# A change to a kernel

A Trainium2 kernel in raw Bass. Each change is traced through the code before it is run; then its result is given, and at the end why.

## The inputs

From the reference program:

~~~python
kernel_name = 'mk_decoder_preln_d1_seqx_r8_6ad89b'
~~~

The reference program's inputs, by name, type and shape:

~~~text
x: float32 [16, 128, 256]
ctx_2048: float32 [16, 128, 256]
L0_attn_q_a_w: float32 [256, 192]
L0_attn_q_a_ln_w: float32 [192]
L0_attn_q_b_w: float32 [192, 6144]
L0_attn_kv_a_w: float32 [256, 128]
L0_attn_kv_a_ln_w: float32 [64]
L0_attn_kv_b_w: float32 [64, 8192]
L0_attn_o_w: float32 [4096, 256]
L0_xattn_time_decay: float32 [256]
L0_xattn_time_first: float32 [256]
L0_ffn_Wr: float32 [256, 8]
L0_ffn_Wg: float32 [8, 256, 176]
L0_ffn_Wu: float32 [8, 256, 176]
L0_ffn_Wd: float32 [8, 176, 256]
L0_ffn_Sg: float32 [256, 704]
L0_ffn_Su: float32 [256, 704]
L0_ffn_Sd: float32 [704, 256]
L0_ffn_Wsg: float32 [256, 1]
~~~

## The kernel

This version passes the check below. Parts that the changes do not touch are left out, as marked.

~~~python
import concourse.bass as bass
from concourse import mybir
from contextlib import ExitStack
import numpy as np
F32 = mybir.dt.float32
F32R = mybir.dt.float32r
BF16 = mybir.dt.bfloat16
I32 = mybir.dt.int32
ALU = mybir.AluOpType
ACT = mybir.ActivationFunctionType
AX = mybir.AxisListType
B, S, D = 16, 128, 256
TOK = B * S
KT = D // 128
CH = 512
NCH = TOK // CH
# ... lines 17 to 24 left out
E, TOPK, FE, FS = 8, 2, 176, 704
# ... lines 26 to 31 left out
WT = 256
WB = WT // S
# ... lines 34 to 40 left out
PE_END_SLOTS = {1: (2,), 8: (13,)}
DVE_MID_SLOTS = {1: (1,), 8: (12,)}
DVE_SLOTS = {0: (0,), 1: (2,), 2: (3, 4), 3: (6,), 4: (7, 8), 5: (9,), 6: (10,), 7: (11,), 8: (13,), 9: (14,), 10: (15,)}
ACT_SLOTS = {1: (0,), 2: (3,), 3: (5,), 8: (11,), 9: (13,), 10: (14,), 13: (16,)}
POOL_SLOTS = {1: (1,), 2: (3,), 3: (6,), 5: (8, 9), 8: (12,), 9: (14,)}
WAVE_STARTS = (11, 21)
MCOL = 128 + 2 * QR2 + KVLR + 2 * DR
VCOL = KVLR + D
LEAD = 6
MW_SLOTS = (19, 21, 25, 27)
WO_SLOTS = (1, 5)
Y_SLOTS = (1, 2)
FCOL = 2 * KT * 128 + D
STAGES = 2
FTS = -(-FS // 128)
TILES = NCH * FTS
PIECES = FTS + 2 * E
EARLY = 4
NW = TOK // WT
RW = D + 2
NT = TOK * TOPK // 128 + E - 1
HT = TOK * E // 128
RING = 6
# ... lines 64 to 70 stand in the diff
DVE_HALF = {0: (0,), 1: (1,), 2: (2,), 3: (3, 4), 4: (6,), 5: (7, 8), 6: (9,), 7: (10,), 8: (11,), 9: (12,),
            10: (13,), 11: (14,), 12: (15,), 14: (18,)}
ACT_HALF = {0: (0,), 2: (3,), 4: (5,), 8: (11,), 10: (13,), 11: (14,), 13: (16, 17)}
POOL_HALF = {1: (1,), 3: (3,), 4: (6,), 6: (8, 9), 9: (12,), 11: (14,), 15: (19,)}
PE_TAILS = {0: ((0, 17), (0, 18)), 1: ((1, 16), (1, 17)), 3: ((1, 18),)}
DVE_TAILS = {1: ((0, 18),), 4: ((1, 18),)}
ACT_TAILS = {0: ((0, 17),), 2: ((1, 16),), 4: ((1, 17),)}
POOL_TAILS = {2: ((0, 19),), 6: ((1, 19),)}
def fws(f):
    return min(128, FS - 128 * f)
def arrivals(n):
    return 16 * sum(3 if m < FTS else 2 if m < FTS + E else 1 for m in range(n % STAGES, n + 1, STAGES))
def half_parts(table, tails, h):
    begun = [(w, h - 8 * (w - WAVES)) for w in range(WAVES, NW)]
    return ([(w, part) for w, at in begun if 0 <= at < 8 for part in table.get(at, ())],
            list(tails.get(h, ())) + [(w, part) for w, at in begun if at >= 8 for part in table.get(at, ())])
def wave_parts(slots, k):
    return [(w, part) for w in range(WAVES) for part in slots.get(k - WAVE_STARTS[w], ())]
class Linked:
    def __init__(self, eng, sem):
        self.eng, self.sem, self.made = eng, sem, 0
    def link(self, result):
        result.then_inc(self.sem, 1)
        self.made += 1
        self.eng.wait_ge(self.sem, self.made)
def decoder_program(nc, xT_d, ctx_d, td_d, tf_d, qaw_d, qaln_d, kvw_d, kvln_d, head_d, wr_d,
                    wgu_d, wd_d, rope_d, mask_d, ident_d, low_d, sel_d, out_d):
    stack = ExitStack()
    with stack:
        def sem(name):
            return stack.enter_context(nc.semaphore(name))
        def sb(ctx, name, shape, dt=F32):
            return ctx.enter_context(nc.sbuf_tensor(name, shape, dt))
        x = sb(stack, "x", [128, KT, TOK])
        ident = sb(stack, "ident", [128, 128])
        mean_w = sb(stack, "mean_w", [128, 128])
        power = sb(stack, "power", [128, 3 * BC])
        td = sb(stack, "td", [128, KT])
        tf = sb(stack, "tf", [128, KT])
        wr = sb(stack, "wr", [128, KT, NR])
# ... lines 111 to 117 stand in the diff
        rinv = [sb(stack, f"rinv{i}", [128, WB]) for i in range(2)]
        lg = sb(stack, "lg", [128, WB, NR])
        pr = sb(stack, "pr", [128, WB, E])
        rt = sb(stack, "rt", [128, 2, WB])
        rank = sb(stack, "rank", [128, WB, E])
        chosen = sb(stack, "chosen", [128, 2, WB, TOPK, E])
        picked = sb(stack, "picked", [128, 2, WB, E], BF16)
        counts = sb(stack, "counts", [128, B + 1, E], BF16)
        place = sb(stack, "place", [128, WB, E])
        placed = sb(stack, "placed", [128, WB, TOPK])
        pos = sb(stack, "pos", [128, B, TOPK], I32)
        wts = sb(stack, "wts", [128, B, TOPK])
        sig = sb(stack, "sig", [128, B])
        earlier = sb(stack, "earlier", [128, S], BF16)
        ones = sb(stack, "ones", [128, 128], BF16)
        ci = sb(stack, "ci", [128, NCONST], I32)
        cf = sb(stack, "cf", [128, NCONST])
        hrow = sb(stack, "hrow", [128, WB, TOPK, RW])
        tots = sb(stack, "tots", [128, 4, E])
        tabi = sb(stack, "tabi", [128, 2, NT], I32)
        after = ExitStack()
        rows = sb(after, "rows", [128, RING, RW])
        hTh = sb(after, "hTh", [128, 2, D], F32R)
        hTl = sb(after, "hTl", [128, 2, D], F32R)
        gated = sb(after, "gated", [128, 2, FE])
        acts = sb(after, "acts", [128, 2, 256])
# ... lines 144 to 149 stand in the diff
        kp, pp, e1b, e2b, g, aa, bb = (sb(stack, n, [128, SEGS, SEG]) for n in
                                       ("kp", "pp", "e1b", "e2b", "g", "aa", "bb"))
        e1, e2 = (sb(stack, n, [128, SEGS, S]) for n in ("e1", "e2"))
        att = ExitStack()
        maskb = sb(att, "maskb", [128, S], BF16)
        identb = sb(att, "identb", [128, 128], BF16)
        meanl_w = sb(att, "meanl_w", [128, 2])
        epsr = sb(att, "epsr", [128, 3 * BC])
        rope = sb(att, "rope", [128, 4, S])
        ka = sb(att, "ka", [128, TOK])
        ckv = sb(att, "ckv", [128, B, KVLR])
        qa = sb(att, "qa", [128, 2, HG, CH])
        qt = sb(att, "qt", [128, 2, CH])
        qs = sb(att, "qs", [128, 2, CH])
        nmax = sb(att, "nmax", [128, 2, HG])
        rsum = sb(att, "rsum", [128, 2, HG])
        pinv = sb(att, "pinv", [128, 2, HG])
        p = sb(att, "p", [128, 2, HG, S])
        pT = sb(att, "pT", [128, 2, HG, S])
        woh = sb(att, "woh", [128, 2 * NP, D], F32R)
        wol = sb(att, "wol", [128, 2 * NP, D], F32R)
        first_use = ExitStack()
        raw_m1 = sb(first_use, "raw_m1", [128, HG, MCOL])
# ... lines 173 to 175 left out
        qn1h = sb(att, "qn1h", [128, TOK], F32R)
        qn1l = sb(att, "qn1l", [128, TOK], F32R)
        qn2 = sb(att, "qn2", [128, TOK], F32R)
# ... lines 179 to 195 left out
        LATE = 16 + 128 + 2 + 3 * BC + 4 * S + TOK + B * KVLR + 2 * HG * CH + 4 * CH + 6 * HG + 4 * HG * S + 4 * NP * D + 4 * NP * CH
        QUERY = 3 * TOK + 4 * HB * 128
# ... lines 198 to 207 left out
        sb(ffn, "pad_late", [128, LATE - 4 * E * KT * FE - 2 * KT * CH - 6 * CH - 2 * FCOL])
        ed = sb(ffn, "ed", [128, E, 2, 2, D], F32R)
        wfh[4] = sb(ffn, "wfh4", [128, FCOL], F32R)
        wfl[4] = sb(ffn, "wfl4", [128, FCOL], F32R)
        sb(ffn, "pad_query", [128, QUERY - 4 * E * D - 2 * FCOL])
        hh[0] = sb(ffn, "hh0", [128, KT, CH], F32R)
        hl[0] = sb(ffn, "hl0", [128, KT, CH], F32R)
        sgs = sb(ffn, "sgs", [128, 2, CH])
        stage = sb(ffn, "stage", [128, STAGES, FCOL])
        combine = ExitStack()
        ysr = sb(combine, "ysr", [128, 2, TOPK, BC, D])
        combine.close()
        for f in range(EARLY):
            wfh[f] = sb(ffn, f"wfh{f}", [128, FCOL], F32R)
            wfl[f] = sb(ffn, f"wfl{f}", [128, FCOL], F32R)
        ffn.close()
        x_in = [sem(f"x_in{t}") for t in range(NCH)]
        ident_in, w_in, const_in, raw_m_in, raw_v_in, v_in, fill_in, out_done = (sem(n) for n in (
            "ident_in", "w_in", "const_in", "raw_m_in", "raw_v_in", "v_in", "fill_in", "out_done"))
        qs_in = [sem("qs_in0"), sem("qs_in1")]
        stage_in = [sem(f"stage_in{i}") for i in range(STAGES)]
        rows_in = [sem(f"rows_in{i}") for i in range(RING)]
# ... lines 230 to 236 stand in the diff
            sem(n) for n in ("pmean_done", "pxc_done", "psq_done", "pvar_done", "pstat_set", "prinv_set",
                             "lvar_done", "lstat_set", "lrinv_set", "pr_done",
                             "pxn_done", "qproj_done", "kproj_done", "qsquares_set", "ksquares_set", "raw_set",
                             "qr_done", "qn_set", "kr_done", "ckn_set", "keys_set", "ckvT_done", "ckv_set"))
        prep_chain = sem("prep_chain")
        mw_done, mwh_set, mwl_set, rot_set, wo_done, woh_set, wol_set = (sem(n) for n in (
            "mw_done", "mwh_set", "mwl_set", "rot_set", "wo_done", "woh_set", "wol_set"))
        qp_done, qcos_set, qt_set, q_set = (sem(n) for n in (
            "qp_done", "qcos_set", "qt_set", "q_set"))
        s_done, max_done, p_done, pinv_set, scaled, pT_done, pT_set, pv_done, oTh_set, oTl_set = (
            sem(n) for n in ("s_done", "max_done", "p_done", "pinv_set", "scaled", "pT_done", "pT_set", "pv_done",
                             "oTh_set", "oTl_set"))
        y_done, y_added = sem("y_done"), sem("y_added")
        piece_h, piece_l = sem("piece_h"), sem("piece_l")
        decay_exp, wkv_ready = sem("decay_exp"), sem("wkv_ready")
        mean_done, xc_done, sq_done, var_done, stat_set, rinv_set, r_done, xn_done = (sem(n) for n in (
            "mean_done", "xc_done", "sq_done", "var_done", "stat_set", "rinv_set", "r_done", "xn_done"))
        (kp_set, ww_set, pp_set, qmax_set, d1_set, d2_set, d3_set, d4_set, e1b_set, e2b_set, e1_set, e2_set, g_set, states_set, e2v_set,
         e1a_set, n_set, wkv_done) = (
            sem(n) for n in ("kp_set", "ww_set", "pp_set", "qmax_set", "d1_set", "d2_set", "d3_set", "d4_set", "e1b_set", "e2b_set", "e1_set",
                             "e2_set", "g_set", "states_set", "e2v_set", "e1a_set", "n_set", "wkv_done"))
        hh_set, hl_set, logit_done, lmax_set, lexp_set, cw_set, sg_done, sg_set = (sem(n) for n in (
            "hh_set", "hl_set", "logit_done", "lmax_set", "lexp_set", "cw_set", "sg_done", "sg_set"))
        tr_done, hrow_set, cnt_done, meta_set, table_set = (sem(n) for n in (
            "tr_done", "hrow_set", "cnt_done", "meta_set", "table_set"))
        gate_done, up_done, silu_done, mix_done, acth_set, actl_set, down_done, z_added = [
            sem(n) for n in ("gate_done", "up_done", "silu_done", "mix_done", "acth_set", "actl_set", "down_done",
                             "z_added")]
        (rT_done, hTh_set, hTl_set, gu_done, gated_set, acts_set, aT_done, ah_set, al_set, dn_done, yrow_set, comb_done,
         comb_added) = [
            sem(n) for n in ("rT_done", "hTh_set", "hTl_set", "gu_done", "gated_set", "acts_set", "aT_done", "ah_set",
                             "al_set", "dn_done", "yrow_set", "comb_done", "comb_added")]
        wave_chain = sem("wave_chain")
# ... lines 270 to 275 left out
        def toks(t):
            return bass.ds(t * CH, CH)
# ... lines 278 to 283 left out
        def wtoks(w):
            return bass.ds(w * WT, WT)
        def held(a, w):
            return a[w // WAVES % 2][:, :, bass.ds(w % WAVES * WT, WT)]
# ... lines 288 to 304 left out
        def split_of(n):
# ... lines 306 to 311 left out
            return whole[:, 0, :], whole[:, 1, :], 2 * D
# ... lines 313 to 319 left out
        def _(sp):
# ... lines 321 to 346 left out
            def load_piece(n):
# ... lines 348 to 363 left out
                else:
                    first = FE * (n - FTS - E)
                    sp.dma_start(dst[:, 0:2 * D].rearrange("p (k n) -> p k n", k=2),
                                 wd_d[first:first + 256, :].rearrange("(k p) n -> p k n", k=2)).then_inc(arrived, 16)
            def fill_scratch(j):
                lo, hi = FILL * j, min(FILL * j + FILL, HT + 1)
                sp.dma_start(hs_d.rearrange("(n p) c -> p n c", p=128)[:, lo:hi, :],
                             hrow[:, 0, 0, :].unsqueeze(1).to_broadcast([128, hi - lo, RW])).then_inc(fill_in, 16)
# ... lines 372 to 379 left out
            for gi in range(NB):
# ... lines 381 to 385 left out
                for k in range(BQ):
                    if BQ <= BQ * gi + k < BQ + FILLS:
                        if BQ * gi + k == BQ:
                            sp.wait_ge(fill_set, 1)
# ... lines 390 to 408 left out
                    if last and k == WAVE_STARTS[0] + 8:
                        sp.wait_ge(wkv_done, 1)
                        load_v_wave(1)
            sp.wait_ge(wkv_done, WAVES)
            load_v_wave(WAVES)
            for slot in range(HALF_SLOTS // 2):
                if FTS + slot < PIECES:
                    load_piece(FTS + slot)
                if slot % 4 == 3 and WAVES + slot // 4 + 1 < NW:
                    w = WAVES + slot // 4 + 1
                    sp.wait_ge(wkv_done, w)
                    load_v_wave(w)
            sp.wait_ge(table_set, 1)
            sp.wait_ge(scattered, 16 * WB * TOPK * NW)
            for i in range(NT):
                tile = sp.value_load(tabi[0:1, 0, i:i + 1], min_val=0, max_val=HT)
                now(sp, y_out[i % RING], 16 * (i // RING))
                sp.dma_start(rows[:, i % RING, :], hs_d.rearrange("(n p) c -> n p c", p=128)[bass.ds(tile, 1), :, :]
                             .rearrange("a p c -> (a p) c")).then_inc(rows_in[i % RING], 16)
            for j in range(RING):
                sp.wait_ge(y_out[j], 16 * len(range(j, NT, RING)))
            for c in range(NCH + 1):
                if c < NCH:
                    now(sp, comb_done, c - 1)
                    for k in range(TOPK):
                        sp.dma_start(ysr[:, c % 2, k, :, :], ys_d[TOK * k + CH * c:TOK * k + CH * c + CH, :]
                                     .rearrange("(b p) n -> p b n", p=128)).then_inc(ys_in[c % 2], 16)
                if c:
                    sp.wait_ge(comb_added, KT * c)
                    sp.dma_start(out_d[:, :, toks(c - 1)], x[:, :, toks(c - 1)]).then_inc(out_done, 16)
            sp.wait_ge(out_done, 16 * NCH)
        @block.gpsimd
        def _(pool):
            pool.memset(mean_w[:, :], 1.0 / D)
            pool.memset(power[:, :], -0.5)
            pool.memset(meanl_w[:, 0:1], 1.0 / QLR)
            pool.memset(meanl_w[:, 1:2], 1.0 / KVLR)
            pool.memset(epsr[:, 0:BC], LN_EPS)
            pool.memset(epsr[:, BC:], RMS_EPS)
# ... lines 448 to 460 stand in the diff
            raise_power(NORM_COLS, pstat_set, prinv_set, 0)
            for u in range(NCH + 1):
                if u:
                    raise_power(LATENT_COLS, lstat_set, lrinv_set, u - 1)
                if u + 1 < NCH:
                    raise_power(NORM_COLS, pstat_set, prinv_set, u + 1)
            def rot_parts(made, i, src=raw_m):
                pool.wait_ge(mwh_set, made + 1)
                pool.tensor_tensor(mwl[:, heads(i), :, KVLR:], rotated(src, i), mwh[:, heads(i), :, KVLR:].bitcast(F32),
                                   ALU.subtract).then_inc(rot_set, 1)
            def take_sine(job, m, turn):
                pool.wait_ge(qs_in[m % 2], 32 * turn)
                pool.wait_ge(qcos_set, job + 1)
                query = qa[:, m // HG % 2, m % HG, :]
                pool.tensor_tensor(query, query, qs[:, m % 2, :], ALU.subtract).then_inc(q_set, 1)
            def scale_probs(n, m):
                pool.wait_ge(pinv_set, n + 1)
                pool.tensor_tensor(p[:, m % 2, :, :], p[:, m % 2, :, :],
                                   pinv[:, m % 2, :].unsqueeze(2).to_broadcast([128, HG, S]), ALU.mult
                                   ).then_inc(scaled, 1)
            for i in range(HG):
                rot_parts(i, i, raw_m if i < 2 else raw_m1)
            for job in range(LEAD - 1):
# ... lines 484 to 487 left out
            def pool_part(w, part):
                if part in (1, 12):
                    inverse_deviation(w, part // 12)
                elif part == 3:
                    before, after = pp[:, :, 0:S], pp[:, :, 1:]
                    pool.wait_ge(pp_set, w + 1)
                    pool.tensor_tensor(e1b[:, :, 1:], before, after, ALU.subtract).then_inc(d1_set, 1)
                    pool.tensor_tensor(e2b[:, :, 1:], kp[:, :, 1:], after, ALU.subtract).then_inc(d2_set, 1)
# ... lines 496 to 513 left out
                elif part == 19:
                    pool.wait_ge(hrow_set, w + 1)
                    pool.wait_ge(meta_set, w + 1)
                    for b in range(WB):
                        for k in range(TOPK):
                            pool.indirect_dma_start(
                                hs_d, bass.IndirectOffsetOnAxis(pos[:, WB * w + b, k:k + 1], 0), hrow[:, b, k, :],
                                None, bounds_check=HT * 128 - 1, oob_is_err=True).then_inc(scattered, 16)
# ... lines 522 to 529 left out
                    if lead < BQ or not last:
                        take_sine(BQ * gi + lead, lead, BQ // 2 * gi + lead // 2 + 1)
                    if k - 1 in MW_SLOTS and not last:
                        i = MW_SLOTS.index(k - 1)
                        rot_parts(4 * gi + 4 + i, i)
                    if last:
                        if k % 2 == 0 and 1 <= k // 2 <= EARLY:
                            low_piece(k // 2 - 1)
                        if k == BQ - 3:
                            low_piece(EARLY)
                        for w, part in wave_parts(POOL_SLOTS, k):
                            pool_part(w, part)
            over_groups(pool, pool_group)
            for h in range(HALF_SLOTS):
                slot = h // 2
                for part in sum(half_parts(POOL_HALF, POOL_TAILS, h), []):
                    pool_part(*part)
                if h % 2:
                    if slot in TILE_SLOTS:
                        t = TILE_SLOTS.index(slot)
                        w = fws(t % FTS)
                        pool.wait_ge(acth_set, t + 1)
                        pool.tensor_tensor(actl[0:w, t % 2, :], act_s[0:w, t % 2, :], f32(acth[0:w, t % 2, :]),
# ... lines 553 to 563 stand in the diff
            link = linked.link
            def mw_low(made, i, src=bank(ABSORB_BANK)):
                dve.wait_ge(mwh_set, made + 1)
                dve.tensor_tensor(mwl[:, heads(i), :, 0:KVLR],
                                  src[:, 0:4 * KVLR].rearrange("p (h a c) -> p h a c", h=2, a=2),
                                  mwh[:, heads(i), :, 0:KVLR].bitcast(F32), ALU.subtract).then_inc(mwl_set, 1)
            def center_chunk(t):
                dve.wait_ge(pmean_done, t + 1)
                now(dve, kproj_done, t - 1)
                dve.tensor_tensor(xc[:, t % 2, :, :], x[:, :, toks(t)], over_k(bank(NORM_BANK)), ALU.subtract
                                  ).then_inc(pxc_done, 1)
            def query_latent(t):
                dve.wait_ge(raw_set, t + 1)
                dve.wait_ge(qr_done, t + 1)
                r = bank(RQ_BANK)
                dve.scalar_tensor_tensor(pt1[:, :], raw[:, t % 2, 0, :], lnw[:, 0:1], r, ALU.mult, ALU.mult)
                link(dve.scalar_tensor_tensor(pt2[:, :], raw[:, t % 2, 1, :], lnw[:, 1:2], r, ALU.mult, ALU.mult))
                dve.tensor_copy(qn1h[:, toks(t)], pt1[:, :])
                link(dve.tensor_copy(qn2[:, toks(t)], pt2[:, :]))
                dve.tensor_tensor(qn1l[:, toks(t)], pt1[:, :], f32(qn1h[:, toks(t)]), ALU.subtract)
                low_rows = qn2[QR2:, toks(t)]
                link(dve.tensor_tensor(low_rows, pt2[QR2:, :], f32(low_rows), ALU.subtract))
                dve.sem_inc(qn_set, 1)
# ... lines 587 to 598 left out
            def statistic(src, cols, ready, done, t):
                dve.wait_ge(ready, t + 1)
                dve.tensor_tensor(pstat[:, cols], src[:, cols], epsr[:, cols], ALU.add).then_inc(done, 1)
            def norm_chunk(t):
                statistic(bank(NORM_BANK), NORM_COLS, pvar_done, pstat_set, t)
                dve.wait_ge(pr_done, t + 1)
                dve.tensor_tensor(xc[:, t % 2, :, :], xc[:, t % 2, :, :], over_k(bank(NORM_BANK)), ALU.mult
                                  ).then_inc(pxn_done, 1)
            center_chunk(0)
            norm_chunk(0)
            for u in range(NCH + 1):
                if u:
                    statistic(bank(LSTAT_BANK), LATENT_COLS, lvar_done, lstat_set, u - 1)
                if u == NCH:
                    for i in range(HG):
                        mw_low(i, i, bank(P_BANK + i))
                if u:
                    dve.wait_ge(w_in, 16 * 5)
                if u + 1 < NCH:
                    center_chunk(u + 1)
                    norm_chunk(u + 1)
                if u:
                    query_latent(u - 1)
# ... lines 622 to 628 stand in the diff
            link(dve.tensor_scalar(td[:, :], td[:, :], -1.0, None, ALU.mult))
            link(dve.memset(wdec[:, :, :], 0.0))
            for k in range(KT):
                real = wdec[:, WB * k:WB * (k + 1), 1:]
                dve.tensor_scalar(real, real, td[:, k:k + 1], None, ALU.add)
            dve.memset(wdec[:, :, 0:1], NEG)
            dve.memset(kp[:, :, 0:1], NEG)
            dve.memset(e1b[:, :, 0:1], 0.0)
            dve.memset(e2b[:, :, 0:1], 0.0)
            link(dve.memset(g[:, :, 0:1], 0.0))
            dve.sem_inc(wkv_ready, 1)
            def wo_low(gi, h):
                dve.wait_ge(woh_set, 2 * gi + h + 1)
                dve.tensor_tensor(wol[:, NP * h:NP * h + NP, :].rearrange("p a n -> p (a n)"), bank(ABSORB_BANK),
                                  f32(woh[:, NP * h:NP * h + NP, :]).rearrange("p a n -> p (a n)"), ALU.subtract
                                  ).then_inc(wol_set, 1)
            def take_query(job, m, turn):
                par = m // HG % 2
                dve.wait_ge(qp_done, job + 1)
                now(dve, s_done, HG * (m // HG) - HG + job - m)
                dve.tensor_tensor(by_b(qa[:, par, m % HG, :]), by_b(bank(Q_BANK)), over_b(rope[:, 0, :]), ALU.mult
                                  ).then_inc(qcos_set, 1)
                now(dve, qs_in[m % 2], 32 * turn)
# ... lines 652 to 675 left out
            wave = Linked(dve, wave_chain)
# ... lines 677 to 711 left out
            def denominator_state(w):
                dve.wait_ge(e1b_set, w + 1)
                dve.wait_ge(e2b_set, w + 1)
                wave.link(dve.tensor_tensor_scan(flat(bb), flat(e1b), flat(e2b), 0.0, ALU.mult, ALU.add))
# ... lines 716 to 718 left out
            def denominator(w):
# ... lines 720 to 722 left out
                wave.link(dve.tensor_tensor(qq, e1[:, :, :], bb[:, :, 0:S], ALU.mult))
                wave.link(dve.tensor_tensor(qq, qq, e2[:, :, :], ALU.add))
            def add_wkv(w):
                qq = quotient(w)
                dve.wait_ge(n_set, w + 1)
                wave.link(dve.tensor_tensor(qq, g[:, :, 1:], qq, ALU.mult))
# ... lines 729 to 731 left out
                last.then_inc(wkv_done, 1)
            def logits(w):
                dve.wait_ge(logit_done, w + 1)
                wave.link(dve.tensor_copy(lg[:, :, :],
                                          choice_bank(w)[:, 0:WB * NR].rearrange("p (b e) -> p b e", e=NR)))
                wave.link(dve.tensor_reduce(rt[:, 0, :], lg[:, :, 0:E], AX.X, ALU.max))
                dve.tensor_tensor(pr[:, :, :], lg[:, :, 0:E], over_e(rt[:, 0, :]), ALU.subtract).then_inc(lmax_set, 1)
            def choose(w):
                dve.wait_ge(lexp_set, w + 1)
                wave.link(dve.tensor_reduce(rt[:, 1, :], pr[:, :, :], AX.X, ALU.add))
                wave.link(dve.reciprocal(rt[:, 1, :], rt[:, 1, :]))
                wave.link(dve.tensor_tensor(pr[:, :, :], pr[:, :, :], over_e(rt[:, 1, :]), ALU.mult))
                gt, eq = (sqw[w % 2][:, k, 0:WB * E * E].rearrange("p (b i j) -> p b i j", b=WB, i=E) for k in range(2))
                weighed = sqw[w % 2][:, 1, 0:WB * TOPK * E].rearrange("p (b k e) -> p b k e", b=WB, k=TOPK)
# ... lines 746 to 748 left out
                wave.link(dve.tensor_tensor(eq, other, own, ALU.is_equal))
                wave.link(dve.tensor_tensor(eq, eq, low[:, :, :].unsqueeze(1).to_broadcast([128, WB, E, E]), ALU.mult))
                wave.link(dve.tensor_tensor(gt, gt, eq, ALU.add))
                dve.tensor_scalar(rt[:, 0, :], lg[:, :, E], 1.0, None, ALU.add)
                wave.link(dve.tensor_reduce(rank[:, :, :], gt, AX.X, ALU.add))
                dve.reciprocal(sig[:, WB * w:WB * w + WB], rt[:, 0, :])
                dve.tensor_scalar(picked[:, w % 2, :, :], rank[:, :, :], TOPK - 0.5, None, ALU.is_lt)
                wave.link(dve.tensor_tensor(chosen[:, w % 2, :, :, :],
                                            rank[:, :, :].unsqueeze(2).to_broadcast([128, WB, TOPK, E]),
                                            cf[:, 111:111 + TOPK].unsqueeze(1).unsqueeze(3)
                                            .to_broadcast([128, WB, TOPK, E]), ALU.is_equal))
                dve.tensor_tensor(weighed, chosen[:, w % 2, :, :, :],
                                  pr[:, :, :].unsqueeze(2).to_broadcast([128, WB, TOPK, E]), ALU.mult)
                wave.link(dve.tensor_tensor(counts[:, WB * w + 1, :], counts[:, WB * w, :], picked[:, w % 2, 0, :], ALU.add))
                dve.tensor_reduce(wts[:, WB * w:WB * w + WB, :], weighed, AX.X, ALU.add)
                dve.tensor_tensor(counts[:, WB * w + 2, :], counts[:, WB * w + 1, :], picked[:, w % 2, 1, :], ALU.add
                                  ).then_inc(cw_set, 1)
            def row_places(w):
                weighed = chosen[:, w % 2, :, :, :]
                dve.wait_ge(cnt_done, w + 1)
                wave.link(dve.tensor_tensor(place[:, :, :], bank(C_BANK)[:, 0:WB * E].rearrange("p (b e) -> p b e", e=E),
                                            cf[:, 87:87 + E].unsqueeze(1).to_broadcast([128, WB, E]), ALU.add))
                wave.link(dve.tensor_tensor(weighed, weighed,
                                            place[:, :, :].unsqueeze(2).to_broadcast([128, WB, TOPK, E]), ALU.mult))
                wave.link(dve.tensor_reduce(placed[:, :, :], weighed, AX.X, ALU.add))
                if w == 0:
# ... lines 775 to 781 stand in the diff
                def over_tiles(ap):
                    return ap.unsqueeze(1).to_broadcast([128, NT, E])
                def span(a):
                    return a[:, :, :].rearrange("p a b -> p (a b)")[:, 0:NT * E].rearrange("p (t e) -> p t e", e=E)
                tabf = sqw[1][:, 1, 128:128 + 2 * NT].rearrange("p (i t) -> p i t", i=2)
                dve.wait_ge(hl_set, NW)
                dve.wait_ge(tr_done, NW)
                needed, before, upto, shift = (tots[:, i, :] for i in range(4))
                at = cf[:, 32:32 + NT].unsqueeze(2).to_broadcast([128, NT, E])
                above = span(sqw[0])
                within, value = span(xw[0]), span(xw[1])
                many = sqw[1][:, 0, 0:E * 16].rearrange("p (e j) -> p e j", e=E)
                pairs = sqw[1][:, 1, 0:E * E].rearrange("p (e j) -> p e j", e=E)
                wave.link(dve.tensor_tensor(many, bank(C_BANK)[:, WB * E:WB * E + E].unsqueeze(2).to_broadcast([128, E, 16]),
                                            cf[:, 71:87].unsqueeze(1).to_broadcast([128, E, 16]), ALU.is_gt))
                wave.link(dve.tensor_reduce(needed, many, AX.X, ALU.add))
                wave.link(dve.tensor_tensor(pairs, low[:, :, :], needed.unsqueeze(1).to_broadcast([128, E, E]), ALU.mult))
                wave.link(dve.tensor_reduce(before, pairs, AX.X, ALU.add))
                dve.tensor_tensor(above, at, over_tiles(before), ALU.is_ge)
                dve.tensor_tensor(shift, cf[:, 95:95 + E], before, ALU.subtract)
                wave.link(dve.tensor_tensor(upto, before, needed, ALU.add))
                dve.tensor_tensor(value, at, over_tiles(shift), ALU.add)
                wave.link(dve.tensor_tensor(within, at, over_tiles(upto), ALU.is_lt))
                wave.link(dve.tensor_tensor(within, within, above, ALU.mult))
                dve.tensor_tensor(value, value, within, ALU.mult)
                wave.link(dve.tensor_tensor(above, within, over_tiles(cf[:, 103:103 + E]), ALU.mult))
                dve.tensor_reduce(tabf[:, 0, :], value, AX.X, ALU.add)
                wave.link(dve.tensor_reduce(tabf[:, 1, :], above, AX.X, ALU.add))
                wave.link(dve.tensor_scalar(tabf[:, 0, :], tabf[:, 0, :], float(HT), None, ALU.add))
                dve.tensor_copy(tabi[:, :, :], tabf).then_inc(table_set, 1)
            def dve_part(w, part):
                qq = quotient(w)
                if part in (0, 11):
                    center(w, part // 11)
                elif part in (1, 12):
                    variance(w, part // 12)
                elif part == 2:
                    running_maximum(w)
                elif part == 3:
                    output_maximum(w)
                elif part == 4:
                    dve.tensor_tensor(e2[:, :, :], e2[:, :, :], qq, ALU.subtract).then_inc(d4_set, 1)
                elif part == 6:
                    denominator_state(w)
                    denominator(w)
                elif part == 8:
                    numerator_state(w)
                elif part in (7, 9):
                    rows = qq[:, WB * (part // 9):WB * (part // 9 + 1), :]
                    wave.link(dve.reciprocal(rows, rows))
                elif part == 10:
                    add_wkv(w)
                elif part == 13:
                    dve.wait_ge(r_done, 2 * w + 2)
                    dve.tensor_tensor(xw[w % 2][:, :, :], xw[w % 2][:, :, :], over_k(choice_bank(w)[:, 0:WT]), ALU.mult
                                      ).then_inc(xn_done, 1)
# ... lines 838 to 841 left out
                elif part == 18:
                    row_places(w)
                    if w == NW - 1:
# ... lines 845 to 872 left out
                add_outputs(NB * HALVES - 1, NCH - 1, m)
            def take_shared(c):
                dve.wait_ge(down_done, FTS * (c + 1))
                dve.wait_ge(sg_set, WAVES * (c + 1))
                for m in range(KT):
                    wave.link(dve.tensor_tensor(bank(Z_BANK + m), bank(Z_BANK + m), sgs[:, c % 2, :], ALU.mult))
                for m in range(KT):
                    dve.tensor_tensor(x[:, m, toks(c)], x[:, m, toks(c)], bank(Z_BANK + m), ALU.add
                                      ).then_inc(z_added, 1)
            for h in range(HALF_SLOTS):
                slot = h // 2
                mine, others = half_parts(DVE_HALF, DVE_TAILS, h)
                t = TILE_SLOTS.index(slot) if slot in TILE_SLOTS else None
                if t is not None and h % 2 == 0 and t >= FTS + 2 and t % FTS == 2:
                    take_shared(t // FTS - 1)
                for part in mine:
                    dve_part(*part)
                if t is not None and h % 2:
                    w = fws(t % FTS)
                    dve.wait_ge(up_done, t + 1)
                    dve.wait_ge(silu_done, t + 1)
                    dve.tensor_tensor(act_s[0:w, t % 2, :], act_s[0:w, t % 2, :], bank(U_BANK)[0:w, :], ALU.mult
                                      ).then_inc(mix_done, 1)
# ... lines 896 to 901 stand in the diff
                    j = i - 2
                    dve.wait_ge(ah_set, j + 1)
                    dve.tensor_tensor(al[:, j % 2, :], bank(EAT_BANK)[:, 0:256], f32(ah[:, j % 2, :]), ALU.subtract
                                      ).then_inc(al_set, 1)
                if 0 <= i - 1 < NT:
                    j = i - 1
                    dve.wait_ge(gated_set, j + 1)
                    now(dve, aT_done, j - 1)
                    dve.tensor_tensor(acts[:, j % 2, 0:FE], gated[:, j % 2, :], bank(EGU_BANK)[:, FE:2 * FE], ALU.mult
# ... lines 911 to 916 stand in the diff
                for m in range(KT):
                    dve.wait_ge(comb_done, c + 1)
                    dve.tensor_tensor(x[:, m, toks(c)], x[:, m, toks(c)], bank(4 + 2 * (c % 2) + m), ALU.add
                                      ).then_inc(comb_added, 1)
        @block.scalar
        def _(act):
            def mw_high(made, i, freed, src=bank(ABSORB_BANK), rot=raw_m):
                act.wait_ge(mw_done, made + 1)
                now(act, qp_done, freed)
                act.activation(mwh[:, heads(i), :, 0:KVLR],
                               src[:, 0:4 * KVLR].rearrange("p (h a c) -> p h a c", h=2, a=2), ACT.Copy)
                act.activation(mwh[:, heads(i), :, KVLR:], rotated(rot, i), ACT.Copy).then_inc(mwh_set, 1)
            def square_chunk(t):
                act.wait_ge(pxc_done, t + 1)
                now(act, pvar_done, t)
                act.activation(sq[:, :, :], xc[:, t % 2, :, :], ACT.Square).then_inc(psq_done, 1)
            square_chunk(0)
            for u in range(NCH + 2):
                if u + 1 < NCH:
                    square_chunk(u + 1)
                if u == NCH:
                    for i in range(HG):
                        mw_high(i, i, 0, bank(P_BANK + i), raw_m if i < 2 else raw_m1)
# ... lines 940 to 994 left out
            def act_part(w, part):
                if part in (0, 11):
                    square(w, part // 11)
                elif part == 3:
                    act.wait_ge(kp_set, w + 1)
                    for k in range(KT):
                        rows = slice(WB * k, WB * (k + 1))
                        last = act.activation(e2[:, rows, :], kp[:, rows, 1:], ACT.Identity, bias=tf[:, k:k + 1])
# ... lines 1003 to 1020 left out
                elif part == 16:
                    act.wait_ge(sg_done, w + 1)
                    now(act, z_added, KT * (w // WAVES - 1))
                    act.activation(sgs[:, w // WAVES % 2, bass.ds(w % WAVES * WT, WT)], share_bank(w)[:, 0:WT], ACT.Copy
                                   ).then_inc(sg_set, 1)
                elif part == 17:
# ... lines 1027 to 1029 left out
                    now(act, scattered, 16 * WB * TOPK * w)
                    act.activation(hrow[:, :, :, 0:D],
                                   bank(T_BANK).rearrange("p (b n) -> p b n", b=WB).unsqueeze(2)
                                   .to_broadcast([128, WB, TOPK, D]), ACT.Copy).then_inc(hrow_set, 1)
# ... lines 1034 to 1085 left out
            for i in range(NT + 3):
                if 0 <= i - 3:
                    j = i - 3
                    act.wait_ge(dn_done, j + 1)
                    if j >= YR:
                        act.wait_ge(y_out[(j - YR) % RING], 16 * ((j - YR) // RING + 1))
                    act.activation(yrow[:, j % YR, :], bank(EY_BANK + j % 2)[:, 0:D], ACT.Copy,
                                   scale=rows[:, j % RING, D + 1:]).then_inc(yrow_set, 1)
                if 0 <= i - 2 < NT:
# ... lines 1095 to 1098 left out
                if 0 <= i - 1 < NT:
# ... lines 1100 to 1103 left out
                if i < NT:
                    act.wait_ge(rT_done, i + 1)
                    now(act, gu_done, i - 1)
                    act.activation(hTh[:, i % 2, :], bank(ET_BANK)[:, 0:D], ACT.Copy).then_inc(hTh_set, 1)
        @block.tensor
        def _(pe):
# ... lines 1110 to 1163 left out
            pe.wait_ge(const_set, 1)
# ... lines 1165 to 1203 left out
            def absorb_outputs(gi, h):
# ... lines 1205 to 1207 left out
                for j in range(NP):
                    for a in range(2):
                        last = mm(bank(ABSORB_BANK)[a * KVLR:(a + 1) * KVLR, j * D:(j + 1) * D],
# ... lines 1211 to 1223 left out
            def scores(n, m, jobs):
                par, b = m // BC % 2, m % BC
                key = bass.ds(batch(m) * S, S)
# ... lines 1227 to 1281 left out
            def pe_part(w, part):
                if part in (0, 11):
# ... lines 1284 to 1292 left out
                    else:
                        pe.wait_ge(wkv_done, w + 1)
# ... lines 1295 to 1319 left out
                elif part == 17:
                    now(pe, hrow_set, w)
                    pe.wait_ge(xn_done, w + 1)
                    for b in range(WB):
                        for k in range(KT):
                            last = pe.transpose(bank(T_BANK)[:, b * D + k * 128:b * D + (k + 1) * 128],
                                                xw[w % 2][:, k, b * S:(b + 1) * S], ident[:, :])
                    last.then_inc(tr_done, 1)
                elif part == 18:
# ... lines 1329 to 1335 left out
                    if w == NW - 1:
# ... lines 1337 to 1415 left out
            pe.wait_ge(hrow_set, NW)
            pe.wait_ge(z_added, KT * NCH)
            expert = {}
            for i in range(NT + 3):
                if 0 <= i - 3:
# ... lines 1421 to 1423 left out
                    for k in range(2):
                        rows_h, rows_l = (a[:, j % 2, 128 * k:128 * (k + 1)] for a in (ah, al))
                        wh, wl = (ed[:, bass.ds(expert[j], 1), n, k, :].rearrange("p a n -> p (a n)") for n in range(2))
                        out = bank(EY_BANK + j % 2)[:, 0:D]
# ... lines 1428 to 1431 left out
                if 0 <= i - 2 < NT:
# ... lines 1433 to 1439 left out
                if 0 <= i - 1 < NT:
# ... lines 1441 to 1444 left out
                    for k in range(KT):
                        toks_h, toks_l = (a[:, j % 2, 128 * k:128 * (k + 1)] for a in (hTh, hTl))
                        wh, wl = (eg[:, bass.ds(expert[j], 1), n, k, :].rearrange("p a n -> p (a n)") for n in range(2))
# ... lines 1448 to 1452 left out
                if i < NT:
                    pe.wait_ge(rows_in[i % RING], 16 * (i // RING + 1))
                    now(pe, hTl_set, i)
                    for k in range(KT):
                        last = pe.transpose(bank(ET_BANK)[:, 128 * k:128 * (k + 1)],
                                            rows[:, i % RING, 128 * k:128 * (k + 1)], ident[:, :])
                    last.then_inc(rT_done, 1)
            for c in range(NCH):
                pe.wait_ge(ys_in[c % 2], 16 * TOPK * (c // 2 + 1))
                now(pe, comb_added, KT * (c - 1))
                for m in range(KT):
                    for b in range(BC):
                        for k in range(TOPK):
                            last = mm(bank(4 + 2 * (c % 2) + m)[:, b * S:(b + 1) * S],
                                      ysr[:, c % 2, k, b, 128 * m:128 * (m + 1)], ident[:, :], k == 0, k == TOPK - 1)
# ... lines 1468 to 1482 left out
def kernel(x, ctx_2048, L0_attn_q_a_w, L0_attn_q_a_ln_w, L0_attn_q_b_w, L0_attn_kv_a_w, L0_attn_kv_a_ln_w,
# ... lines 1484 to 1487 left out
    def feature_major(a):
        return np.asarray(a).reshape(TOK, KT, 128).transpose(2, 1, 0)
# ... lines 1490 to 1500 left out
    vo = np.concatenate([kvb[:, :, DN:].transpose(2, 1, 0), ow.reshape(NH, DV, D).transpose(1, 0, 2)], 2)
    def by_group(a):
        return a.reshape(128, NG, -1).transpose(1, 0, 2)
    def experts(w, shared):
        return np.concatenate([np.asarray(w).transpose(1, 0, 2).reshape(D, E * FE), np.asarray(shared)], 1)
    rope, mask, ident, low, sel = _tables()
    given = [
# ... lines 1508 to 1516 left out
        ("wd", np.concatenate([np.asarray(L0_ffn_Wd).reshape(E * FE, D), np.asarray(L0_ffn_Sd)], 0)),
# ... lines 1518 to 1521 left out
    for name, a in given:
        a = np.ascontiguousarray(a)
        arrays["in_" + name] = a
        args.append(nc.dram_tensor("in_" + name, a.shape, mybir.dt.from_np(a.dtype), kind="ExternalInput").ap())
    args.append(nc.dram_tensor("out", (128, KT, TOK), F32, kind="ExternalOutput").ap())
    decoder_program(nc, *args)
    r = run_bass_kernel_spmd(nc, [arrays], core_ids=[0])
    return np.ascontiguousarray(r.results[0]["out"].transpose(2, 1, 0)).reshape(B, S, D)
~~~

## The check

Each version is built for the chip and then run in the instruction-level simulator with its race detector on. The run must end, and the outputs must be finite and agree with the reference within bounds. A version can fail by a data race, a semaphore race, a deadlock, NaN or inf, wrong values, a read of memory that it has not written, or a refusal by the build. The simulator fills memory that was never written with NaN and refuses most reads of bytes that still belong to an earlier tile. The race detector takes semaphore waits and drains, with what follows from them, as order. Queue order serves between TensorE's matmuls and transposes, except in the row-tile case below; on another engine it does not order a compute instruction's write after an earlier compute instruction's read, whatever the distance. It also counts as data races, when nothing orders them, two engines on one PSUM bank and 32-partition quadrant, reads included; two matmuls from different row tiles of one tiling mode into one bank and quadrant; and two Pool instructions in which different Q7 cores both read or both write the same 16 partitions, the cores being counted from each operand's start partition. A wait on an engine's compute instruction covers its earlier compute instructions. Most reads of SBUF or PSUM bytes last written under another tensor's name are refused, padding included.

## Change 1, to the kernel above

~~~diff
--- before.py
+++ after.py
@@ -64,7 +64,8 @@
 YR = 3
 FILL = 2
 FILLS = -(-(HT + 1) // FILL)
-NCONST = 114
+NCONST = 113
+NOWHERE = 1e9
 HALF_SLOTS = 2 * 34
 TILE_SLOTS = (0, 2, 4, 6, 8, 10) + tuple(range(12, 18)) + tuple(range(20, 26)) + tuple(range(28, 34))
 PE_HALF = {0: (0,), 1: (1,), 2: (2,), 8: (11,), 9: (12,), 10: (13,), 11: (14,), 13: (16, 17), 14: (18,)}
@@ -111,7 +112,7 @@
         low = sb(stack, "low", [128, E, E])
         ps = stack.enter_context(nc.psum_tensor("ps", [128, 8, CH], F32))
         hs_d = nc.dram_tensor("hs", ((HT + 1) * 128, RW), F32, kind="Internal").ap()
-        ys_d = nc.dram_tensor("ys", (TOPK * TOK + 128, D), F32, kind="Internal").ap()
+        ys_d = nc.dram_tensor("ys", (TOPK * TOK + NT * 128, D), F32, kind="Internal").ap()
         xw = [sb(stack, f"xw{i}", [128, KT, WT]) for i in range(2)]
         sqw = [sb(stack, f"sqw{i}", [128, KT, WT]) for i in range(2)]
         stat = [sb(stack, f"stat{i}", [128, WB]) for i in range(2)]
@@ -144,6 +145,9 @@
         ah = sb(after, "ah", [128, 2, 256], F32R)
         al = sb(after, "al", [128, 2, 256], F32R)
         yrow = sb(after, "yrow", [128, YR, D])
+        spare_i = sb(after, "spare_i", [128, NT], I32)
+        spare = sb(after, "spare", [128, NT])
+        row_at = sb(after, "row_at", [128, RING], I32)
         after.close()
         v = sb(stack, "v", [128, SEGS, S])
         wdec = sb(stack, "wdec", [128, SEGS, SEG])
@@ -230,7 +234,7 @@
         y_out = [sem(f"y_out{i}") for i in range(RING)]
         ys_in = [sem("ys_in0"), sem("ys_in1")]
         scattered = sem("scattered")
-        const_set, iota_set, iota_copied, fill_set = sem("const_set"), sem("iota_set"), sem("iota_copied"), sem("fill_set")
+        const_set, iota_set, fill_set = sem("const_set"), sem("iota_set"), sem("fill_set")
         cast_set = sem("cast_set")
         (pmean_done, pxc_done, psq_done, pvar_done, pstat_set, prinv_set, lvar_done, lstat_set, lrinv_set, pr_done, pxn_done, qproj_done, kproj_done,
          qsquares_set, ksquares_set, raw_set, qr_done, qn_set, kr_done, ckn_set, keys_set, ckvT_done, ckv_set) = (
@@ -448,13 +452,15 @@
             pool.memset(qs[:, :, :], 0.0).then_inc(const_set, 1)
             pool.memset(ones[:, :], 1.0)
             pool.memset(counts[:, :, :], 0.0)
-            pool.memset(hrow[:, 0, 0, :], 0.0)
+            pool.memset(hrow[:, 0, 0, 0:D], 0.0)
+            pool.memset(hrow[:, 0, 0, D:D + 1], NOWHERE)
+            pool.memset(hrow[:, 0, 0, D + 1:], 0.0).then_inc(fill_set, 1)
             pool.iota(ci[:, 0:32].rearrange("p (t k) -> p t k", k=TOPK), [[128, B], [TOK, TOPK]], base=0,
                       channel_multiplier=1)
             for lo, n, step, base, across in ((32, NT, 1, 0, 0), (71, 16, 128, 0, 0), (87, E, TOK, 0, 0),
                                               (95, E, 16, -HT, 0), (103, E, 1, 0, 0), (111, TOPK, 1, 0, 0)):
-                pool.iota(ci[:, lo:lo + n], [[step, n]], base=base, channel_multiplier=across)
-            pool.iota(ci[:, 113:114], [[1, 1]], base=TOPK * TOK, channel_multiplier=1).then_inc(iota_set, 1)
+                last = pool.iota(ci[:, lo:lo + n], [[step, n]], base=base, channel_multiplier=across)
+            last.then_inc(iota_set, 1)
             def raise_power(cols, ready, done, t):
                 pool.wait_ge(ready, t + 1)
                 pool.tensor_tensor(prinv[:, cols], pstat[:, cols], power[:, cols], ALU.pow).then_inc(done, 1)
@@ -553,11 +559,13 @@
                                            ALU.subtract).then_inc(actl_set, 1)
                     if FTS - 1 + slot < PIECES:
                         low_piece(FTS - 1 + slot)
+            pool.wait_ge(wkv_done, NW)
+            pool.iota(spare_i[:, :], [[128, NT]], base=TOPK * TOK, channel_multiplier=1).then_inc(iota_set, 1)
             for i in range(NT):
                 pool.wait_ge(yrow_set, i + 1)
                 pool.indirect_dma_start(
-                    ys_d, bass.IndirectOffsetOnAxis(rows[:, i % RING, D:D + 1].bitcast(I32), 0), yrow[:, i % YR, :],
-                    None, bounds_check=TOPK * TOK - 1, oob_is_err=False).then_inc(y_out[i % RING], 16)
+                    ys_d, bass.IndirectOffsetOnAxis(row_at[:, i % RING:i % RING + 1], 0), yrow[:, i % YR, :],
+                    None, bounds_check=TOPK * TOK + NT * 128 - 1, oob_is_err=True).then_inc(y_out[i % RING], 16)
         @block.vector
         def _(dve):
             linked = Linked(dve, prep_chain)
@@ -622,7 +630,6 @@
                     key_latent(u - 1)
             dve.wait_ge(iota_set, 1)
             link(dve.tensor_copy(cf[:, :], ci[:, :]))
-            dve.tensor_copy(hrow[:, 0, 0, D:D + 1].bitcast(I32), cf[:, 113:114]).then_inc(fill_set, 1)
             dve.wait_ge(const_in, 16 * 5)
             dve.tensor_scalar(earlier[:, :], maskf[:, :], -1.0, None, ALU.is_lt)
             dve.wait_ge(decay_exp, 1)
@@ -775,7 +782,7 @@
                     dve.wait_ge(fill_in, 16 * FILLS)
                 now(dve, scattered, 16 * WB * TOPK * w)
                 dve.tensor_copy(pos[:, WB * w:WB * w + WB, :], placed[:, :, :])
-                dve.tensor_copy(hrow[:, :, :, D:D + 1].bitcast(I32),
+                dve.tensor_copy(hrow[:, :, :, D:D + 1],
                                 cf[:, 2 * WB * w:2 * WB * w + 2 * WB].rearrange("p (b k o) -> p b k o", b=WB, o=1))
                 dve.tensor_copy(hrow[:, :, :, D + 1:], wts[:, WB * w:WB * w + WB, :].unsqueeze(3)).then_inc(meta_set, 1)
             def expert_tables():
@@ -896,6 +903,8 @@
                 for part in others:
                     dve_part(*part)
             dve.memset(acts[:, :, FE:], 0.0)
+            dve.wait_ge(iota_set, 2)
+            wave.link(dve.tensor_copy(spare[:, :], spare_i[:, :]))
             take_shared(NCH - 1)
             for i in range(NT + 2):
                 if 0 <= i - 2:
@@ -911,6 +920,8 @@
                                       ).then_inc(acts_set, 1)
                 if i < NT:
                     dve.wait_ge(hTh_set, i + 1)
+                    dve.tensor_tensor(row_at[:, i % RING:i % RING + 1], rows[:, i % RING, D:D + 1], spare[:, i:i + 1],
+                                      ALU.min)
                     dve.tensor_tensor(hTl[:, i % 2, :], bank(ET_BANK)[:, 0:D], f32(hTh[:, i % 2, :]), ALU.subtract
                                       ).then_inc(hTl_set, 1)
             for c in range(NCH):
~~~

### Trace

1. Hunks, in order.
- NCONST 114 to 113; NOWHERE = 1e9 added.
- DRAM `ys_d` grows from TOPK\*TOK+128 to TOPK\*TOK+NT\*128 rows.
- `spare_i` [128,NT] I32, `spare` [128,NT] F32 and `row_at` [128,RING] I32 join the `after` overlay.
- Semaphore `iota_copied` is dropped.
- Pool fills `hrow[:, 0, 0, :]` by three memsets, the last raising `fill_set`. The iota of column 113 goes, and the last loop iota raises `iota_set`.
- Pool, before the expert loop: wait `wkv_done` NW, iota into `spare_i`, second `iota_set` increment. The scatter offset becomes `row_at`, with bound TOPK\*TOK+NT\*128-1 and errors on.
- DVE loses the copy that raised `fill_set`.
- The hrow token column is written as float.
- DVE waits `iota_set` 2 and copies `spare`.
- DVE writes `row_at` by a min, before hTl.

2. Constants. TOK = 2048, TOPK = 2, E = 8, so NT = 32+7 = 39 and HT = 128. The `ci` writes cover 0..31, 32..70, 71..86, 87..94, 95..102, 103..110 and 111..112. That is all of 0..112, so `tensor_copy(cf, ci)` over 113 columns reads nothing unwritten. Column 113 was read only by the removed copy among the printed lines.

3. Does `iota_set` still cover everything? `last` after the loop is the (111, TOPK) iota, the youngest. DVE's `wait_ge(iota_set, 1)` therefore covers the `ones` and `counts` memsets and all iotas. The second increment comes from the same Pool queue and only after `wkv_done` 8, which DVE reaches long after its first wait, so it cannot satisfy that wait. The wait for 2 needs both increments.

4. `fill_set` and `hrow`. Columns 0:256, 256 and 257 are all memset, making RW = 258. The third memset's increment follows the other two; each core takes its shares in order and completion needs all eight cores, so SP's `wait_ge(fill_set, 1)` sees all three. All three start at partition 0, so no two cores share partitions. The DVE overwrite in `row_places` has `wait_ge(fill_in, 16 * FILLS)` at w = 0, which follows SP's wait and hence the memsets. ACT's matching wait is in left-out lines, but that requirement is unchanged by the diff.
The removed DVE copy carried no wait of its own. `link(tensor_copy(cf...))` stays ahead of the remaining DVE code.

5. Where do the new tensors lie? `after` bytes per partition: rows 6\*258\*4 = 6192; hTh and hTl 4096; gated 1408; acts 2048; ah and al 4096; yrow 3072; total 20912. The additions are 156+156+24 = 336, giving 21248. Over the same base lie v 2048, wdec 2064 and seven arrays of 2064, reaching 18560, then e1 to 20608 and e2 to 22656 (SEGS = 4 from the WB\*KT slices, SEG = 129). The new bytes fall inside `e2` and do not reach the attention tensors. Small alignment padding does not change that.

6. Is every `e2` access finished when `spare_i` is written? Printed users are ACT part 3 (write), DVE part 4 (the subtract) and `denominator` (a read, linked). `add_wkv` waits `n_set` and raises `wkv_done` last, after `wave.link` steps. Pool's `wait_ge(wkv_done, NW)` is 8, the last wave. Pool and ACT users of e2 feed `e2_set`, `e2v_set` and `n_set`. Their bodies are partly left out, but the quotient consumes them before `wkv_done`. No printed part after 10 touches e2. The overlay write is thus ordered on Pool.
DVE's own writes to `spare` and `row_at` come after `iota_set` 2, which comes after `wkv_done` 8, so its earlier e2 reads are covered by a semaphore too.

7. Can the new DVE wait deadlock? DVE stops before `take_shared(3)`. Pool must finish its half slots first: the last is `acth_set` 24, which needs `mix_done` from DVE's finished slot loop. PE's chunk-3 downs need chunk 2's Z banks, and `take_shared(2)` runs at t = 20 inside the loop. The ACT sgs wait for w = 7 is KT\*(3-1) = 4, met by chunks 0 and 1. Pool's part 19 needs `hrow_set` and `meta_set`, both issued before. `low_piece` ends at slot 16 (PIECES = 22) and depends on loads and ACT pieces. No line needs `z_added` 8 before Pool's iota, so the wait ends.

8. Values. Trip i = 0: a real row holds a float token index up to 4095, and the min with 4096+p leaves it. A filler row holds 1e9, and the min gives 4096+p. Trip 20 gives filler 6656+p; trip 38 gives 8960+p, at most 9087. The bound is 4096+4992-1 = 9087 and `ys_d` has 9088 rows, so `oob_is_err=True` never fires. Filler targets are unique per (i, p), even when tile HT is fetched several times, so no two writes in flight share a row. fp32 is exact here, and integer output is converted from fp32. `ysr` reads rows 0..4095 only.

9. Operand rules. The min has two SBUF [128,1] fp32 inputs starting at partition 0, so one quadrant, with I32 output in SBUF. Iota on Pool writes SBUF int32. The `spare` copy is linked before the first min, so the same-engine read-after-write hazard in the Trainium skill's VectorE page is closed.

10. Is `rows` landed when DVE reads column 256? `rows_in` to PE transpose, `rT_done`, ACT hTh, then `wait_ge(hTh_set, i + 1)`: yes. Does SP overwrite the slot too early? SP for tile i+6 waits `y_out` of scatter i, which is behind `yrow_set` i+1, behind the down product of tile i, behind `al_set` and the DVE trips at i+1 and i+2. DVE's read is earlier in that queue.

11. `row_at` towards Pool. The min precedes the hTl instruction with its increment; a wait on that or on later `acts_set`/`al_set` covers it. Pool's `yrow_set` i+1 follows through PE and ACT, although PE's exact waits are left out. For reuse at i = 6, DVE needs scatter 0 to have read column 0: SP's `now(sp, y_out[0], 16)`, then `rows_in[0]` 32, PE, ACT and `hTh_set` 7 order it. At i = 38 (slot 2) SP waits `y_out[2]` at 96, six scatters, covering trip 32. This closes with full completion counts.

12. Other readers of the changed column: the transposes take 0:256 and ACT's scale takes D+1:, so 1e9 reaches neither. Filler rows have zero hidden values and scale 0, so yrow stays finite.

13. Weighing. No fault was found. The riskiest new access is the reuse of `row_at[:, i % RING]` without its own semaphore, closed by `now(sp, y_out[i % RING], 16 * (i // RING))` together with PE's `rows_in` wait. The overlay on e2 is next, closed by `pool.wait_ge(wkv_done, NW)`. The version is expected to pass.

Verdict before the run: it passes the check (chance of passing: 88 in 100).

### Result

The version passed the check. It also gave the right result on a Trainium2 chip.

## Why change 1 passed

A near version deadlocked:

~~~text
DeadlockException: Deadlock detected!
simulate(): machine quiescent with 48 timeline(s) still parked — deadlock:
  core 0 I-11757: parked on SemWait { wait: SyncWait { sync_type: semaphore, id: 228, ant_name: Some("mix_done"), wait_mode: sem_ge_imm, wait_value: Some(19), wait_reg: None }, receive_overhead_ns: 29 }
  core 0 I-1177
~~~

From that version to this one:

~~~diff
--- before.py
+++ after.py
@@ -817,6 +817,4 @@
                 wave.link(dve.tensor_scalar(tabf[:, 0, :], tabf[:, 0, :], float(HT), None, ALU.add))
                 dve.tensor_copy(tabi[:, :, :], tabf).then_inc(table_set, 1)
-                dve.wait_ge(iota_set, 2)
-                wave.link(dve.tensor_copy(spare[:, :], spare_i[:, :]))
             def dve_part(w, part):
                 qq = quotient(w)
@@ -906,4 +904,6 @@
                     dve_part(*part)
             dve.memset(acts[:, :, FE:], 0.0)
+            dve.wait_ge(iota_set, 2)
+            wave.link(dve.tensor_copy(spare[:, :], spare_i[:, :]))
             take_shared(NCH - 1)
             for i in range(NT + 2):
~~~

The delicate place is the new loop between Pool and DVE. Pool reaches `pool.iota(spare_i[:, :], ...).then_inc(iota_set, 1)` only after all its half slots, and those wait for `acth_set` of all 24 tiles. `acth_set` rests on DVE's `mix_done`. DVE must therefore not wait for `iota_set` 2 before its last `mix_done`. Here `dve.wait_ge(iota_set, 2)` stands after the slot loop, behind `dve.memset(acts[:, :, FE:], 0.0)`, so it closes no cycle.

The near version put that wait at the end of `expert_tables`, reached from part 18 of wave 7. That wave begins at h = 40 and `DVE_HALF` has 18 at 14, so DVE stops at h = 54, slot 27. By then tiles 0 to 17 are mixed and `mix_done` is 18. Tile 18 belongs to slot 28. The message shows I-11757 parked on `mix_done` with `wait_value: Some(19)`, exactly that increment. Pool, likely among the 48 parked timelines, waits for a later `acth_set` and never issues the iota. The rule comes from the code: a queue stopped at a wait runs nothing behind it, so the awaited increment must not depend on that queue's later work.

The trace in hindsight. The forecast was right. Step 7 decided it: it placed the new DVE wait after the finished slot loop and found that Pool's last `acth_set` 24 needs nothing DVE issues later. Recounted: 24 tiles, `take_shared(2)` at t = 20, last `low_piece` at slot 16, `ys_d` 9088 rows, 336 new bytes inside `e2`. Step 6 rested partly on left-out users of `e2`, and step 11 on PE's left-out waits. The passing run settles both doubts for the simulator's schedule and race detector; the chip run adds a right result, not a proof of order.

To carry over. When an engine's late one-off instruction gains an increment that another engine waits for, list everything the first engine must finish beforehand and check that none of it needs instructions the waiter issues after its wait.
